# A change to a kernel

A Trainium2 kernel in raw Bass. Each change is traced through the code before it is run; then its result is given, and at the end why.

## The inputs

From the reference program:

~~~python
kernel_name = 'mk_hybrid_d4_jaxref_r8_8521d3'
~~~

The reference program's inputs, by name, type and shape:

~~~text
L0_attn_a_X: float32 [8, 512, 128]
L0_attn_a_Wq: float32 [128, 128]
L0_attn_a_Wv: float32 [128, 128]
L0_attn_a_q_norm_w: float32 [16, 8]
L0_attn_a_v_norm_w: float32 [16, 8]
L0_attn_b_Wq: float32 [128, 128]
L0_attn_b_Wk: float32 [128, 128]
L0_attn_b_Wv: float32 [128, 128]
L0_ffn_gate_w: float32 [8, 128]
L0_ffn_expert_bias: float32 [8]
L0_ffn_w_up: float32 [8, 512, 128]
L0_ffn_w_down: float32 [8, 128, 512]
L1_attn_a_Wqkv: float32 [128, 384]
L1_attn_a_bqkv: float32 [384]
L1_attn_a_Wout: float32 [128, 128]
L1_attn_a_bout: float32 [128]
L1_attn_b_Wk: float32 [128, 128]
L1_attn_b_Wq: float32 [128, 128]
L1_attn_b_Wv: float32 [128, 128]
L1_ffn_Wg: float32 [128, 8]
L1_ffn_bg: float32 [8]
L1_ffn_W1: float32 [8, 128, 512]
L1_ffn_b1: float32 [8, 512]
L1_ffn_W2: float32 [8, 512, 128]
L1_ffn_b2: float32 [8, 128]
L2_attn_a_Wq: float32 [128, 128]
L2_attn_a_bq: float32 [128]
L2_attn_a_Wk: float32 [128, 128]
L2_attn_a_bk: float32 [128]
L2_attn_a_Wv: float32 [128, 128]
L2_attn_a_bv: float32 [128]
L2_attn_a_Wo: float32 [128, 128]
L2_attn_a_bo: float32 [128]
L2_attn_b_w_qkv: float32 [128, 384]
L2_attn_b_w_proj: float32 [128, 128]
L2_attn_b_b_proj: float32 [128]
L2_attn_b_ln_gamma: float32 [128]
L2_attn_b_ln_beta: float32 [128]
L2_ffn_w_gate: float32 [352, 128]
L2_ffn_w_up: float32 [352, 128]
L2_ffn_w_down: float32 [128, 352]
L3_attn_a_qkv_w: float32 [384, 128]
L3_attn_a_qkv_b: float32 [384]
L3_attn_a_proj_w: float32 [128, 128]
L3_attn_a_proj_b: float32 [128]
L3_attn_b_w_norm_in: float32 [128]
L3_attn_b_w_norm_out: float32 [128]
L3_attn_b_router_w1: float32 [128, 64]
L3_attn_b_router_w2: float32 [64, 3]
L3_attn_b_router_b2: float32 [3]
L3_attn_b_ttt_w1: float32 [128, 32]
L3_attn_b_ttt_b1: float32 [32]
L3_attn_b_ttt_w2: float32 [32, 32]
L3_attn_b_ttt_b2: float32 [32]
L3_attn_b_lambdas: float32 [8]
L3_attn_b_slr_wq1: float32 [128, 32]
L3_attn_b_slr_wq2: float32 [128, 32]
L3_attn_b_slr_wk1: float32 [128, 32]
L3_attn_b_slr_wk2: float32 [128, 32]
L3_attn_b_slr_wv: float32 [128, 32]
L3_attn_b_slr_wo: float32 [32, 128]
L3_attn_b_slr_lam: float32 []
L3_attn_b_landmarks: float32 [64, 128]
L3_attn_b_mix_w: float32 [256, 128]
L3_attn_b_bus_compress: float32 [128, 128]
L3_attn_b_bus_expand: float32 [128, 128]
L3_attn_b_bus_publish: float32 [128, 128]
L3_ffn_w_gate: float32 [352, 128]
L3_ffn_w_up: float32 [352, 128]
L3_ffn_w_down: float32 [128, 352]
~~~

## The kernel

This version passes the check below. Parts that the changes do not touch are left out, as marked.

~~~python
import math
from contextlib import ExitStack
import numpy as np
import concourse.bass as bass
from concourse import mybir
FP32 = mybir.dt.float32
BF16 = mybir.dt.bfloat16
I32 = mybir.dt.int32
U32 = mybir.dt.uint32
ALU = mybir.AluOpType
ACT = mybir.ActivationFunctionType
AX = mybir.AxisListType
B, S, D = 8, 512, 128
P = 128
NT = B * S // P
TB = S // P
H, HD = 16, 8
PAIRS = H // 2
# ... lines 19 to 22 left out
class Batch:
    def __init__(self, r, step, plus):
        self.r, self.step, self.plus = r, step, plus
    def times(self, n, more=0):
        if self.r is None:
            return self.plus * n + more
        return self.r * (self.step * n) + (self.plus * n + more)
class Signal:
    def __init__(self, sem):
        self.sem, self.base, self.per = sem, PRIME, 0
    def begin(self, per):
        self.per = per
    def at(self, i, k):
        if isinstance(i, Batch):
            return i.times(self.per, self.base + k)
        return i * self.per + (self.base + k)
# ... lines 39 to 43 left out
    def link(self, ins):
        self.k += 1
        ins.then_inc(self.s.sem, 1)
        self.eng.wait_ge(self.s.sem, self.s.at(self.i, self.k))
        if self.passed is not None:
            self.eng.sem_inc(self.passed, 1)
# ... lines 50 to 58 left out
    def sb(self, name, shape, dt=FP32):
        return self.ctx.enter_context(self.nc.sbuf_tensor(name, shape, dt))
# ... lines 61 to 84 left out
def load_stage(core, dram):
    nc = core.nc
    core.pool_passed = core.ctx.enter_context(nc.semaphore("pool_passed"))
    core.w = {}
    core.X = core.sb("X", [P, NT, D])
    core.XN = core.sb("XN", [P, NT, D])
    core.XNT = core.sb("XNT", [P, NT * P])
    core.identf = core.sb("identf", [P, P])
    core.identb = core.sb("identb", [P, P], BF16)
    core.mask_qk = core.sb("mask_qk", [P, P], BF16)
    core.mask_kq = core.sb("mask_kq", [P, P], BF16)
    core.keep_kq = core.sb("keep_kq", [P, P])
    core.ones = core.sb("ones", [P, P])
    core.iota8 = core.sb("iota8", [P, 8])
    core.minus_half = core.sb("minus_half", [P, 8])
    core.w_inT = core.sb("w_inT", [P, 2 * HID])
    core.w_outT = core.sb("w_outT", [P, 3, D])
    core.G = core.sb("G", [P, NT, 8])
    core.loads2 = core.ctx.enter_context(nc.semaphore("weights2_loaded"))
    core.work_base = None
    made = core.ctx.enter_context(nc.semaphore("constants_made"))
    done = core.ctx.enter_context(nc.semaphore("x_loaded"))
    core.loads = core.ctx.enter_context(nc.semaphore("weights_loaded"))
    core.dram = dram
# ... lines 109 to 112 left out
    with nc.Block() as block:
# ... lines 114 to 129 left out
        def _(pool):
            pool.memset(core.identf[:, :], 0.0).then_inc(made, 1)
# ... lines 132 to 157 left out
def norm_stage(core, name):
    nc = core.nc
    with ExitStack() as ctx:
# ... lines 161 to 164 left out
        xs = ctx.enter_context(nc.sbuf_tensor(f"{name}_xs", [P, 2, TB, D], FP32))
        ps = ctx.enter_context(nc.psum_tensor(f"{name}_ps", [P, 2, S], FP32))
        R = B // 2
        sig = core.begin(dve_step=16, stats_ready=2, rstd_ready=2, norm_ready=2, normT_in_psum=2,
                         normT_ready=2)
        dve_step, stats_ready, rstd_ready, norm_ready, normT_in_psum, normT_ready = sig
        block = ctx.enter_context(nc.Block())
        @block.vector
        def _(dve):
            with dve.Fori(0, R) as i:
                ch = Chain(dve_step, dve, i)
                for u in range(2):
# ... lines 177 to 183 left out
                    dve.tensor_scalar(var[:, :], mv[:, u, :, 1], LN_EPS, None, ALU.add).then_inc(stats_ready.sem, 1)
                    dve.wait_ge(rstd_ready.sem, rstd_ready.at(i, u + 1))
# ... lines 186 to 194 left out
        def _(pool):
            with pool.Fori(0, R) as i:
                for u in range(2):
                    pool.wait_ge(stats_ready.sem, stats_ready.at(i, u + 1))
                    pool.tensor_tensor(rstd[:, :], var[:, :], core.minus_half[:, 0:TB], ALU.pow).then_inc(rstd_ready.sem, 1)
        @block.tensor
        def _(pe):
            with pe.Fori(0, R) as i:
                for u in range(2):
                    pe.wait_ge(norm_ready.sem, norm_ready.at(i, u + 1))
                    pe.wait_ge(normT_ready.sem, normT_ready.at(i, u - 1))
                    for t in range(TB):
                        tr = pe.transpose(ps[:, u, t * P:(t + 1) * P], xs[:, u, t, :], core.identf[:, :])
                    tr.then_inc(normT_in_psum.sem, 1)
        @block.scalar
        def _(act):
            with act.Fori(0, R) as i:
                for u in range(2):
                    act.wait_ge(normT_in_psum.sem, normT_in_psum.at(i, u + 1))
                    act.activation(core.XNT[:, bass.ds(i * (2 * S) + u * S, S)], ps[:, u, :], ACT.Copy).then_inc(normT_ready.sem, 1)
    core.end(R, sig)
# ... lines 216 to 228 left out
def heads_attention_stage(core, name, w, wo=None, bo=None, bias=None, rope=True, eps=0.0, out_norm=None,
                          grouped=False):
    nc = core.nc
    scale = 1.0 if grouped else 1.0 / math.sqrt(HD)
    causal = not grouped
    first_q = [P * k if causal else 0 for k in range(TB)]
    keys = [P * (q + 1) if causal else S for q in range(TB)]
# ... lines 236 to 242 stand in the diff
            return ctx.enter_context(nc.sbuf_tensor(f"{name}_{n}", shape, dt))
        def psum(n, shape, dt=FP32):
            return ctx.enter_context(nc.psum_tensor(f"{name}_{n}", shape, dt))
        xT = sb("xT", [P, S])
        qkv = sb("qkv", [P, TB, 3 * D])
# ... lines 248 to 250 left out
        q_rest = sb("q_rest", [P, TB * H, HD])
        q_tmp = sb("q_tmp", [P, TB * H, HD])
        k_rest = sb("k_rest", [P, TB * H, HD])
        k_tmp = sb("k_tmp", [P, TB * H, HD])
        room = [core.w[n][:, :, :].rearrange("p a b -> p (a b)").bitcast(BF16) if len(core.w[n].shape) == 3 else
# ... lines 256 to 270 stand in the diff
            aoT = sb("aoT", [P, S])
        if normed:
            stats = sb("stats", [P, TB, 6])
            mv = sb("mv", [P, TB, 2])
            var = sb("var", [P, TB])
            rstd = sb("rstd", [P, TB])
# ... lines 277 to 295 stand in the diff
        block = ctx.enter_context(nc.Block())
        def all_batches(eng, start, batch, finish):
            start()
            batch(Batch(None, 0, 0), 0, False, True)
            with eng.Fori(0, (B - 2) // 2) as r:
                for k in (1, 2):
                    batch(Batch(r, 2, k), k % 2, True, True)
            batch(Batch(None, 0, B - 1), (B - 1) % 2, True, False)
            finish()
        @block.tensor
        def _(pe):
            def projection(i, t):
                pe.wait_ge(xT_ready.sem, xT_ready.at(i, 2))
                pe.matmul(ps_tr[:, 0:3 * D], xT[:, t * P:(t + 1) * P], w[:, :],
                          start=True, stop=True).then_inc(proj_in_psum.sem, 1)
            def transposes(i, j, u):
                if j % PAIRS == 0:
                    pe.wait_ge(qv_ready.sem, qv_ready.at(i, j // PAIRS + 1))
                    pe.wait_ge(k_ready.sem, k_ready.at(i, j // PAIRS + 1))
                c = j % PAIRS
                for n, src in enumerate((qs[u], ks[u])):
                    for t in range(TB):
                        tr = pe.transpose(tr_b[:, n * S + t * P:n * S + (t + 1) * P],
                                          src[:, t, c * P:(c + 1) * P], core.identb[:, :])
                tr.then_inc(qkT_in_psum.sem, 1)
            def transposes2(i, j, u):
                pe.wait_ge(max_ready.sem, max_ready.at(i, j + 1))
                for t in range(TB):
                    tr = pe.transpose(tr_b[:, t * P:(t + 1) * P], qs[u][:, t, j * P:(j + 1) * P], core.identb[:, :])
                tr.then_inc(q2T_in_psum.sem, 1)
            def scores(i, j, qt):
                for hh in range(2):
                    n = 8 * j + 2 * qt + hh
                    pe.wait_ge(scores_read.sem, scores_read.at(i, n - 1))
                    r = slice(64 * hh, 64 * hh + 64)
                    mm = pe.matmul(ps_s[hh][:, 0:keys[qt]], qkT[r, j % 2, 0, qt * P:(qt + 1) * P],
                                   qkT[r, j % 2, 1, 0:keys[qt]], start=True, stop=not causal, skip_group_check=True)
                    if causal:
                        mm = pe.matmul(ps_s[hh][:, P * qt:P * (qt + 1)], core.identb[:, :], core.mask_qk[:, :],
                                       start=False, stop=True, skip_group_check=True)
                    mm.then_inc(scores_ready.sem, 1)
            def scoresT(i, j, kt):
                n = TB * j + kt
                pe.wait_ge(probs_ready.sem, probs_ready.at(i, n - 1))
                for hh in range(2):
                    r = slice(64 * hh, 64 * hh + 64)
                    mm = pe.matmul(ps_t[n % 2][:, hh, 0:S - first_q[kt]], qkT[r, j % 2, 1, kt * P:(kt + 1) * P],
                                   q2T[r, j % 2, first_q[kt]:S], start=True, stop=not causal, skip_group_check=True)
                    if causal:
                        mm = pe.matmul(ps_t[n % 2][:, hh, 0:P], core.identb[:, :], core.mask_kq[:, :],
                                       start=False, stop=True, skip_group_check=True)
                mm.then_inc(scoresT_ready.sem, 1)
            def values(i, j, u, hh):
# ... lines 349 to 367 stand in the diff
            def output_projection(i, n):
                pe.wait_ge(attnT_ready.sem, attnT_ready.at(i, n))
                for t in range(TB):
                    mm = pe.matmul(ps_tr[:, t * P:(t + 1) * P], aoT[:, t * P:(t + 1) * P], wo[:, :], start=True, stop=True)
                mm.then_inc(out_ready.sem, 1)
            def start():
                before = Batch(None, 0, -1)
                for t in range(TB):
                    projection(before, t)
                    pe.wait_ge(proj_read.sem, proj_read.at(0, t + 1))
                transposes(Batch(None, 0, 0), 0, 0)
                pe.wait_ge(qkT_ready.sem, qkT_ready.at(0, 1))
                for qt in range(TB):
                    scores(Batch(None, 0, 0), 0, qt)
# ... lines 382 to 391 stand in the diff
                    transposes2(i, j, u)
                    pe.wait_ge(q2T_ready.sem, q2T_ready.at(i, j + 1))
                    for x in range(TB):
                        if more:
                            scores(i, j + 1, x)
# ... lines 397 to 416 stand in the diff
        def _(act):
            def copy_x(i):
                act.wait_ge(proj_in_psum.sem, proj_in_psum.at(i, TB))
                act.activation(xT[:, :], core.XNT[:, bass.ds(i.times(S, S), S)], ACT.Copy).then_inc(xT_ready.sem, 1)
            def copy_qk(i, j):
# ... lines 422 to 427 stand in the diff
            def start():
                copy_x(Batch(None, 0, -1))
                act.wait_ge(qkT_in_psum.sem, qkT_in_psum.at(0, 1))
                act.activation(qkT[:, 0, :, :], tr_b.rearrange("p (a s) -> p a s", a=2), ACT.Copy).then_inc(qkT_ready.sem, 1)
            def batch(i, u, behind, ahead):
# ... lines 433 to 438 stand in the diff
                    act.activation(q2T[:, j % 2, :], tr_b[:, 0:S], ACT.Copy).then_inc(q2T_ready.sem, 1)
                    act.wait_ge(pv_ready.sem, pv_ready.at(i, j - 1))
                    for kt in range(TB):
                        n = TB * j + kt
# ... lines 443 to 451 stand in the diff
        @block.gpsimd
        def _(pool):
            for u in range(2):
                pool.memset(ks[u], 0.0).then_inc(started, 1)
# ... lines 456 to 462 stand in the diff
                pool.wait_ge(rotated.sem, rotated.at(i, 2))
                pool.sem_inc(core.pool_passed, 1)
                src = (rot[:, :, H:2 * H, :] if rope else qkv[:, :, D:2 * D].rearrange("p t (h d) -> p t h d", d=HD))
                ksrc = k_tmp[:, :, :].rearrange("p (t h) d -> p t h d", t=TB)
                ch.link(pool.tensor_copy(ksrc, src))
# ... lines 468 to 471 left out
            def reciprocal_root(i, n):
                pool.wait_ge(stats_ready.sem, stats_ready.at(i, n))
                pool.tensor_tensor(rstd[:, :], var[:, :], core.minus_half[:, 0:TB], ALU.pow).then_inc(rstd_ready.sem, 1)
            def batch(i, u, behind, ahead):
                if behind and normed:
                    reciprocal_root(i, 0)
                if ahead:
                    split_k(i, 1 - u)
            def finish():
                if normed:
                    reciprocal_root(Batch(None, 0, B - 1), 1)
            all_batches(pool, lambda: split_k(Batch(None, 0, -1), 0), batch, finish)
        @block.vector
        def _(dve):
# ... lines 486 to 489 left out
            def read_projection(i, t, ch):
                dve.wait_ge(proj_in_psum.sem, proj_in_psum.at(i, TB + t + 1))
                if t == 0:
                    dve.wait_ge(k_ready.sem, k_ready.at(i, 1))
                src = ps_tr[:, 0:3 * D]
                if grouped:
                    for g in range(4):
                        for r in range(4):
                            dst = qkv[:, :, :].rearrange("p n (a h d) -> p a n h d", a=3, d=HD)
                            e = dve.tensor_copy(dst[32 * g:32 * g + 32, :, :, 4 * t + r, :],
                                                src[32 * r:32 * r + 32, :].rearrange("p (a n g d) -> p a n g d", a=3, n=4, g=4)[:, :, :, g, :])
                elif bias is not None:
                    e = dve.tensor_tensor(qkv[:, t, :], src, bias[:, :], ALU.add)
                else:
                    e = dve.tensor_copy(qkv[:, t, :], src)
                e.then_inc(proj_read.sem, 1)
                dve.wait_ge(proj_read.sem, proj_read.at(i, TB + t + 1))
            def rotate(i, u, ch):
                qk = qkv[:, :, 0:2 * D].rearrange("p t (h d) -> p t h d", d=HD)
                dve.memset(q4[u][:, :, M_ROW:M_ROW + 3], 0.0)
                if rope:
                    cos = core.w["rope"][:, :, 0:1, :].broadcast_to([P, TB, 2 * H, HD])
                    sin = core.w["rope"][:, :, 1:2, :].broadcast_to([P, TB, 2 * H, HD])
# ... lines 513 to 516 left out
                else:
                    dve.memset(den[:, 0, :], 0.0).then_inc(rotated.sem, 1)
                dve.wait_ge(rotated.sem, rotated.at(i, 2))
            def split_q(i, u, ch):
# ... lines 521 to 525 left out
                dve.tensor_copy(v1[u][:, :, :, 0:HD], qkv[:, :, 2 * D:3 * D].rearrange("p t (h d) -> p t h d", d=HD)).then_inc(qv_ready.sem, 1)
            def maxima(i, j, u, ch, between=None):
                for qt in range(TB):
                    for hh in range(2):
                        n = 8 * j + 2 * qt + hh
                        c = 2 * (j % PAIRS) + hh
                        dve.wait_ge(scores_ready.sem, scores_ready.at(i, n + 1))
                        dve.tensor_reduce(negm[:, qt, c:c + 1], ps_s[hh][:, 0:keys[qt]],
                                          AX.X, ALU.max, negate=True).then_inc(scores_read.sem, 1)
                    if qt == 2 and between is not None:
                        between()
                dve.wait_ge(scores_read.sem, scores_read.at(i, 8 * (j + 1)))
                c = 2 * (j % PAIRS)
                q5 = qs[u].rearrange("p t (h s) -> p t h s", s=SLOT)[:, :, c:c + 2, :]
                src = negm[:, :, c:c + 2]
                for n in range(3):
                    place = q5[:, :, :, M_ROW + n]
                    e = dve.tensor_copy(place, src)
                    if n == 2:
                        e.then_inc(max_ready.sem, 1)
                        break
                    ch.link(e)
# ... lines 548 to 564 stand in the diff
                            dst = y[:, :, :].rearrange("p t (n g d) -> p t n g d", n=4, g=4)[32 * r:32 * r + 32, :, :, g, :]
                            e = dve.tensor_copy(dst, src)
                    ch.link(e)
                    xi = core.XN[:, here, :]
                    ch.link(dve.tensor_tensor(xi, xi, y[:, :, :], ALU.add))
                    return
                dve.wait_ge(out_ready.sem, out_ready.at(i, n + 1))
                y2 = y[:, :, :]
                po = ps_tr[:, :].rearrange("p (t d) -> p t d", t=TB)
                if bo is not None:
                    e = dve.tensor_tensor(y2, po, bo[:, :].rearrange("p (a d) -> p a d", a=1).broadcast_to([P, TB, D]), ALU.add)
                else:
                    e = dve.tensor_copy(y2, po)
                e.then_inc(out_read.sem, 1)
                dve.wait_ge(out_read.sem, out_read.at(i, n + 1))
                if normed:
                    ch.link(dve.tensor_tensor(y2, y2, core.XN[:, here, :], ALU.add))
                    for t in range(TB):
                        e = dve.bn_stats(stats[:, t, :], y[:, t, :])
                    ch.link(e)
                    dve.memset(den[:, 0, :], 0.0)
                    for t in range(TB):
                        e = dve.bn_aggr(mv[:, t, :], stats[:, t, :])
                    ch.link(e)
                    dve.tensor_scalar(var[:, :], mv[:, :, 1], LN_EPS, None, ALU.add).then_inc(stats_ready.sem, 1)
                    dve.wait_ge(rstd_ready.sem, rstd_ready.at(i, n + 1))
                    for t in range(TB):
                        e = dve.tensor_scalar(y[:, t, :], y[:, t, :], mv[:, t, 0:1], rstd[:, t:t + 1], ALU.subtract, ALU.mult)
                    ch.link(e)
                    for k, op in enumerate((ALU.mult, ALU.add)):
                        ch.link(dve.tensor_tensor(y2, y2, out_norm[:, k * D:(k + 1) * D].rearrange("p (a d) -> p a d", a=1).broadcast_to([P, TB, D]), op))
                xi = core.X[:, here, :]
                ch.link(dve.tensor_tensor(xi, xi, y2, ALU.add))
            def start():
                before = Batch(None, 0, -1)
                ch = Chain(dve_step, dve, 0)
                for t in range(TB):
                    read_projection(before, t, ch)
                rotate(before, 0, ch)
                split_q(before, 0, ch)
                maxima(Batch(None, 0, 0), 0, 0, ch)
                ch.close()
# ... lines 607 to 633 stand in the diff
    core.end(B, sig)
    core.end(B + 2, [dve_step])
    core.end(B, [pool_step])
def batch_norm_stage(core, name):
    nc = core.nc
    with ExitStack() as ctx:
        def sb(n, shape, dt=FP32):
            return ctx.enter_context(nc.sbuf_tensor(f"{name}_{n}", shape, dt))
        stats = sb("stats", [P, TB, 6])
        mv = sb("mv", [P, 2])
        both = sb("both", [P, 2])
# ... lines 645 to 652 left out
        ps = ctx.enter_context(nc.psum_tensor(f"{name}_ps", [P, 2], FP32))
        sig = core.begin(dve_step=12, stats_ready=1, out_ready=1, sum_ready=1, rstd_ready=1)
        dve_step, stats_ready, out_ready, sum_ready, rstd_ready = sig
# ... lines 656 to 658 left out
        def _(dve):
            dve.memset(average[:, :], 1.0 / P).then_inc(made, 1)
            with dve.Fori(0, B) as i:
# ... lines 662 to 670 left out
                dve.tensor_tensor(both[:, 1:2], sq[:, :], mv[:, 1:2], ALU.add).then_inc(stats_ready.sem, 1)
                dve.wait_ge(out_ready.sem, out_ready.at(i, 1))
# ... lines 673 to 676 left out
                dve.wait_ge(rstd_ready.sem, rstd_ready.at(i, 1))
# ... lines 678 to 682 left out
        def _(pool):
            with pool.Fori(0, B) as i:
                pool.wait_ge(sum_ready.sem, sum_ready.at(i, 1))
                pool.tensor_tensor(rstd[:, :], var[:, :], core.minus_half[:, 0:1], ALU.pow).then_inc(rstd_ready.sem, 1)
        @block.tensor
        def _(pe):
            pe.wait_ge(made, 1)
            with pe.Fori(0, B) as i:
                pe.wait_ge(stats_ready.sem, stats_ready.at(i, 1))
                pe.matmul(ps[:, :], average[:, :], both[:, :], start=True, stop=True).then_inc(out_ready.sem, 1)
    core.end(B, sig)
def single_head_attention_stage(core, name, w):
    nc = core.nc
    scale = 1.0 / math.sqrt(D)
    with ExitStack() as ctx:
        def sb(n, shape, dt=FP32):
            return ctx.enter_context(nc.sbuf_tensor(f"{name}_{n}", shape, dt))
        def psum(n, shape, dt=FP32):
            return ctx.enter_context(nc.psum_tensor(f"{name}_{n}", shape, dt))
# ... lines 702 to 707 left out
        E = sb("E", [P, TB, S])
        total = sb("total", [P, TB])
        rec = sb("rec", [P, TB])
# ... lines 711 to 715 left out
        sig = core.begin(dve_step=32, xT_ready=1, proj_in_psum=1, proj_read=2, qv_ready=1, scores_ready=TB, max_ready=TB,
                         probs_ready=TB, pvT_ready=TB, pvT_read=TB, out_ready=1, out_read=1)
# ... lines 718 to 720 left out
        def probabilities_back(pe, i, qt):
            pe.wait_ge(probs_ready.sem, probs_ready.at(i, qt + 1))
            pe.wait_ge(probsT_ready.sem, probsT_ready.at(i, qt - 1))
            for kt in range(qt + 1):
                tr = pe.transpose(ps_e[qt % 2][:, kt * P:(kt + 1) * P], E[:, qt, kt * P:(kt + 1) * P], core.identf[:, :])
            tr.then_inc(probsT_in_psum.sem, 1)
        @block.tensor
        def _(pe):
            with pe.Fori(0, B) as i:
# ... lines 730 to 736 left out
                for qt in range(TB):
                    pe.wait_ge(probs_ready.sem, probs_ready.at(i, qt - 1))
                    n = P * (qt + 1)
                    pe.matmul(ps_s[qt % 2][:, 0:n], qT[:, qt * P:n], kT[:, 0:n], start=True, stop=False, skip_group_check=True)
                    pe.matmul(ps_s[qt % 2][:, qt * P:n], core.identb[:, :], core.mask_qk[:, :],
                              start=False, stop=True, skip_group_check=True).then_inc(scores_ready.sem, 1)
# ... lines 743 to 746 left out
                pe.wait_ge(out_read.sem, out_read.at(i, 0))
# ... lines 748 to 752 left out
                mm.then_inc(out_ready.sem, 1)
        @block.scalar
        def _(act):
            with act.Fori(0, B) as i:
                act.wait_ge(proj_in_psum.sem, proj_in_psum.at(i, 0))
                act.activation(xT[:, :], core.XNT[:, bass.ds(i * S, S)], ACT.Copy).then_inc(xT_ready.sem, 1)
                act.wait_ge(scores_ready.sem, scores_ready.at(i, 0))
                act.wait_ge(proj_in_psum.sem, proj_in_psum.at(i, 1))
                act.activation(qT[:, :], ps_q[:, :], ACT.Copy).then_inc(qk_ready.sem, 1)
                act.activation(kT[:, :], ps_k[:, :], ACT.Copy).then_inc(qk_ready.sem, 1)
                for qt in range(TB):
# ... lines 764 to 766 left out
                    act.activation(E[:, qt, 0:n], ps_s[qt % 2][:, 0:n], ACT.Exp, bias=negm[:, qt:qt + 1], scale=scale,
                                   accum_out=total[:, qt:qt + 1]).then_inc(probs_ready.sem, 1)
        @block.vector
        def _(dve):
            with dve.Fori(0, B) as i:
# ... lines 772 to 774 left out
                def back(qt):
                    dve.wait_ge(probsT_in_psum.sem, probsT_in_psum.at(i, qt + 1))
                    n = P * (qt + 1)
                    dve.tensor_copy(ET[:, qt, 0:n], ps_e[qt % 2][:, 0:n]).then_inc(probsT_ready.sem, 1)
# ... lines 779 to 785 left out
                dve.wait_ge(probs_ready.sem, probs_ready.at(i, TB))
                ch.link(dve.reciprocal(rec[:, :], total[:, :]))
                dve.wait_ge(out_ready.sem, out_ready.at(i, 1))
                r = rec[:, :].rearrange("p (t a) -> p t a", a=1).broadcast_to([P, TB, D])
                dve.tensor_tensor(y[:, :, :], ps_o[:, :].rearrange("p (t d) -> p t d", t=TB), r, ALU.mult).then_inc(out_read.sem, 1)
                dve.wait_ge(out_read.sem, out_read.at(i, 1))
# ... lines 792 to 795 left out
def linear_attention_stage(core, name, w, norm_w, head_mask, block_mask):
    nc = core.nc
    with ExitStack() as ctx:
        def sb(n, shape, dt=FP32):
            return ctx.enter_context(nc.sbuf_tensor(f"{name}_{n}", shape, dt))
        def psum(n, shape, dt=FP32):
            return ctx.enter_context(nc.psum_tensor(f"{name}_{n}", shape, dt))
# ... lines 803 to 819 left out
        sig = core.begin(dve_step=16, xT_ready=1, proj_in_psum=1, stats_ready=1, rstd_ready=1, qv_ready=1,
                         qkT_in_psum=1, qkT_ready=5, state_ready=1, state_used=1, scores_ready=H, scores_read=H,
                         pv_ready=H, out_read=1)
# ... lines 823 to 826 left out
        def _(pe):
            with pe.Fori(0, B) as i:
# ... lines 829 to 833 left out
                for t in range(TB):
                    tr = pe.transpose(ps_q[:, t * P:(t + 1) * P], qv[:, t, 0:D], core.identf[:, :])
                tr.then_inc(qT_in_psum.sem, 1)
# ... lines 837 to 851 left out
                pe.wait_ge(out_read.sem, out_read.at(i, 0))
                for t in range(1, TB):
                    pe.matmul(ps_o[:, t, :], qT[:, t * P:(t + 1) * P], state[:, t - 1, :], start=(t == 1), stop=False, skip_group_check=True)
                for h in range(H):
# ... lines 856 to 861 left out
                    mm.then_inc(pv_ready.sem, 1)
        @block.scalar
        def _(act):
            with act.Fori(0, B) as i:
                act.wait_ge(pv_ready.sem, pv_ready.at(i, 0))
                act.activation(xT[:, :], core.XNT[:, bass.ds(i * S, S)], ACT.Copy).then_inc(xT_ready.sem, 1)
                act.wait_ge(qT_in_psum.sem, qT_in_psum.at(i, 1))
                for n in range(4):
                    act.activation(qTm[:, n, :], ps_q[:, :], ACT.Copy, scale=head_mask[:, n:n + 1]).then_inc(qT_ready.sem, 1)
                act.activation(qT[:, :], ps_q[:, :], ACT.Copy).then_inc(qT_ready.sem, 1)
        @block.gpsimd
        def _(pool):
            with pool.Fori(0, B) as i:
                pool.wait_ge(stats_ready.sem, stats_ready.at(i, 1))
                pool.tensor_tensor(rstd[:, :, :], ms[:, :, :],
                                   core.minus_half[:, 0:1].rearrange("p (a b) -> p a b", a=1).broadcast_to([P, TB, 2 * H]),
                                   ALU.pow).then_inc(rstd_ready.sem, 1)
        @block.vector
        def _(dve):
            with dve.Fori(0, B) as i:
# ... lines 882 to 887 left out
                dve.tensor_scalar(ms[:, :, :], ms[:, :, :], 1.0 / HD, 1e-8, ALU.mult, ALU.add).then_inc(stats_ready.sem, 1)
                dve.wait_ge(rstd_ready.sem, rstd_ready.at(i, 1))
# ... lines 890 to 899 left out
                for h in range(H):
                    dve.wait_ge(scores_ready.sem, scores_ready.at(i, h + 1))
                    dve.wait_ge(pv_ready.sem, pv_ready.at(i, h - NA + 1))
                    dve.tensor_tensor(A[:, h % NA, :, :], ps_s[h % NA][:, :, :], keep, ALU.mult).then_inc(scores_read.sem, 1)
                dve.wait_ge(pv_ready.sem, pv_ready.at(i, H))
                dve.tensor_copy(y[:, :, :], ps_o[:, :, :]).then_inc(out_read.sem, 1)
                dve.wait_ge(out_read.sem, out_read.at(i, 1))
# ... lines 907 to 910 left out
def batch_attention_stage(core, name, w, bias, wo, bo):
# ... lines 912 to 914 left out
    with ExitStack() as ctx:
        def sb(n, shape, dt=FP32):
            return ctx.enter_context(nc.sbuf_tensor(f"{name}_{n}", shape, dt))
        def psum(n, shape, dt=FP32):
            return ctx.enter_context(nc.psum_tensor(f"{name}_{n}", shape, dt))
# ... lines 920 to 934 left out
        sig = core.begin(dve_step=32, xT_ready=1, proj_in_psum=B, proj_read=B, gate_ready=1, exp_ready=1,
# ... lines 936 to 940 left out
        def _(pe):
            with pe.Fori(0, TB) as i:
                pe.wait_ge(xT_ready.sem, xT_ready.at(i, 1))
                for b in range(B):
                    pe.wait_ge(proj_read.sem, proj_read.at(i, b - 3))
                    pe.matmul(ps_p[b % 4][:, :], xT[:, b, :], w[:, :], start=True, stop=True).then_inc(proj_in_psum.sem, 1)
                pe.wait_ge(attn_ready.sem, attn_ready.at(i, 1))
                for n in range(2):
                    for b in range(4):
                        tr = pe.transpose(ps_t[n][:, b, :], att[:, 4 * n + b, :], core.identf[:, :])
                    tr.then_inc(attnT_in_psum.sem, 1)
                for n in range(2):
                    pe.wait_ge(attnT_ready.sem, attnT_ready.at(i, n + 1))
                    pe.wait_ge(out_read.sem, out_read.at(i, n - 1))
                    for b in range(4):
                        mm = pe.matmul(ps_o[n][:, b, :], attT[:, 4 * n + b, :], wo[:, :], start=True, stop=True)
                    mm.then_inc(out_ready.sem, 1)
        @block.scalar
        def _(act):
            with act.Fori(0, TB) as i:
                act.wait_ge(proj_in_psum.sem, proj_in_psum.at(i, 0))
                act.activation(xT[:, :, :], core.XNT[:, :].rearrange("p (b t n) -> p b t n", b=B, t=TB)[:, :, bass.ds(i, 1), :]
                               .rearrange("p b a n -> p b (a n)"), ACT.Copy).then_inc(xT_ready.sem, 1)
                act.wait_ge(scores_ready.sem, scores_ready.at(i, 1))
                act.activation(e[:, :, :, :], sc[:, :, :, :], ACT.Exp, scale=scale).then_inc(probs_ready.sem, 1)
# ... lines 966 to 1020 left out
def mixer_stage(core, name, w, meanT):
# ... lines 1022 to 1025 left out
    with ExitStack() as ctx:
        def sb(n, shape, dt=FP32):
            return ctx.enter_context(nc.sbuf_tensor(f"{name}_{n}", shape, dt))
        def psum(n, shape, dt=FP32):
            return ctx.enter_context(nc.psum_tensor(f"{name}_{n}", shape, dt))
# ... lines 1031 to 1057 left out
        rec = sb("rec", [P, 2 * TB])
        E = sb("E", [P, 4, S])
# ... lines 1060 to 1069 left out
        ps_m = psum("ps_m", [P, S])
# ... lines 1071 to 1073 left out
        sig = core.begin(dve_step=48, stats_ready=2, rstd_ready=2, norm_ready=1, normT_in_psum=1, normT_ready=1,
# ... lines 1075 to 1077 left out
                         pv_ready=1, pv_read=1, out_ready=1, mixed_ready=1, down_ready=1, output_ready=1, mean_in_psum=1)
# ... lines 1079 to 1085 left out
        def _(pe):
            with pe.Fori(0, B) as i:
                pe.wait_ge(norm_ready.sem, norm_ready.at(i, 1))
                for t in range(TB):
                    tr = pe.transpose(ps_x[:, t * P:(t + 1) * P], xn[:, t, :], core.identf[:, :])
# ... lines 1091 to 1103 left out
                def back(qt):
                    pe.wait_ge(attn_ready.sem, attn_ready.at(i, qt + 1))
                    pe.wait_ge(attnT_ready.sem, attnT_ready.at(i, qt - 1))
                    for kt in range(TB):
                        tr = pe.transpose(ps_e[qt % 2][:, kt, :], wt[:, qt % 2, kt * P:(kt + 1) * P], core.identf[:, :])
                    tr.then_inc(attnT_in_psum.sem, 1)
# ... lines 1110 to 1253 left out
        def sb(n, shape, dt=FP32):
            return ctx.enter_context(nc.sbuf_tensor(f"{name}_{n}", shape, dt))
# ... lines 1256 to 1285 left out
def gates_stage(core, name, w, bias, top2, b2=None):
    nc = core.nc
    NE = 8
    with ExitStack() as ctx:
        def sb(n, shape, dt=FP32):
            return ctx.enter_context(nc.sbuf_tensor(f"{name}_{n}", shape, dt))
# ... lines 1292 to 1305 left out
        ps_gT = ctx.enter_context(nc.psum_tensor(f"{name}_ps_gT", [NE, S], FP32))
        ps_b = ctx.enter_context(nc.psum_tensor(f"{name}_ps_b", [P, TB, D], FP32))
        biased = int(b2 is not None)
        sig = core.begin(dve_step=32, xT_ready=1, proj_in_psum=1, proj_read=1, gate_ready=1, exp_ready=int(top2),
                         attnT_in_psum=biased, attnT_ready=biased, out_ready=biased)
        dve_step, xT_ready, proj_in_psum, proj_read, gate_ready, exp_ready, gT_in_psum, gT_ready, out_ready = sig
# ... lines 1312 to 1324 left out
        def _(pe):
            with pe.Fori(0, B) as i:
# ... lines 1327 to 1331 left out
                if b2 is not None:
                    pe.wait_ge(gate_ready.sem, gate_ready.at(i, 1))
                    for t in range(TB):
                        tr = pe.transpose(ps_gT[:, t * P:(t + 1) * P], g_s[:, t, :], core.identf[:, :])
# ... lines 1336 to 1394 left out
def experts_stage(core, name, up, down, b1=None, out_norm=False):
    nc = core.nc
    NE, NC = 8, 4
    with ExitStack() as ctx:
        def sb(n, shape, dt=FP32):
            return ctx.enter_context(nc.sbuf_tensor(f"{name}_{n}", shape, dt))
# ... lines 1401 to 1409 left out
        sig = core.begin(dve_step=64, up_ready=NE * NC, act_ready=NE * NC, down_ready=NE, down_read=NE,
                         stats_ready=int(out_norm), rstd_ready=int(out_norm))
        dve_step, up_ready, act_ready, down_ready, down_read, stats_ready, rstd_ready = sig
# ... lines 1413 to 1518 left out
    ch.link(dve.tensor_reduce(scale, x, AX.X, ALU.max, apply_absolute_value=True))
# ... lines 1520 to 1528 left out
def quantized_weights_stage(core, name, w_in, w_out):
# ... lines 1530 to 1532 left out
    with ExitStack() as ctx:
        def sb(n, shape, dt=FP32):
            return ctx.enter_context(nc.sbuf_tensor(f"{name}_{n}", shape, dt))
# ... lines 1536 to 1542 left out
        ps_out = [ctx.enter_context(nc.psum_tensor(f"{name}_out{n}", [P, D], FP32)) for n in range(3)]
        sig = core.begin(dve_step=32, quant_ready=2, quantT_in_psum=1)
        dve_step, quant_ready, quantT_in_psum = sig
# ... lines 1546 to 1561 left out
        def _(pe):
# ... lines 1563 to 1567 left out
            for c, (lo, hi) in enumerate(CHUNKS):
                tr = pe.transpose(ps_out[c][0:hi - lo, :], bw[:, lo:hi], core.identf[:, :])
            tr.then_inc(quantT_in_psum.sem, 1)
    core.end(1, sig)
def quantized_ffn_stage(core, name):
# ... lines 1573 to 1575 left out
    with ExitStack() as ctx:
        def sb(n, shape, dt=FP32):
            return ctx.enter_context(nc.sbuf_tensor(f"{name}_{n}", shape, dt))
# ... lines 1579 to 1589 left out
        ps_x = ctx.enter_context(nc.psum_tensor(f"{name}_ps_x", [P, S], FP32))
        ps_g = [ctx.enter_context(nc.psum_tensor(f"{name}_g{n}", [P, 2, S], FP32)) for n in range(2)]
        ps_h = [ctx.enter_context(nc.psum_tensor(f"{name}_h{n}", [P, S], FP32)) for n in range(2)]
        ps_o = ctx.enter_context(nc.psum_tensor(f"{name}_o", [P, TB, D], FP32))
        sig = core.begin(dve_step=32, xq_ready=1, xqT_in_psum=1, xT_ready=1, up_ready=TB, act_ready=TB, mul_done=TB,
# ... lines 1595 to 1630 left out
        def _(pe):
            def input_products(i, n):
                pe.wait_ge(xq_ready.sem, xq_ready.at(i, n + 1))
                for t in range(TB):
                    tr = pe.transpose(ps_x[:, t * P:(t + 1) * P], xq[:, t, :], core.identf[:, :])
# ... lines 1636 to 1643 left out
            def batch(i, ahead):
                pe.wait_ge(quant_ready.sem, quant_ready.at(i, 1))
                for c, (lo, hi) in enumerate(CHUNKS):
                    pe.wait_ge(quantT_ready.sem, quantT_ready.at(i, c - 1))
                    for t in range(TB):
                        tr = pe.transpose(ps_h[c % 2][0:hi - lo, t * P:(t + 1) * P], hq[:, t, lo:hi], core.identf[:, :])
# ... lines 1650 to 1698 left out
        core = Core(nc, ctx)
# ... lines 1700 to 1777 left out
    ch = np.arange(D)
# ... lines 1779 to 1836 left out
~~~

## The check

Each version is built for the chip and then run in the instruction-level simulator with its race detector on. The run must end, and the outputs must be finite and agree with the reference within bounds. A version can fail by a data race, a semaphore race, a deadlock, NaN or inf, wrong values, a read of memory that it has not written, or a refusal by the build. The simulator fills memory that was never written with NaN and refuses most reads of bytes that still belong to an earlier tile. The race detector takes semaphore waits and drains, with what follows from them, as order. Queue order serves between TensorE's matmuls and transposes, except in the row-tile case below; on another engine it does not order a compute instruction's write after an earlier compute instruction's read, whatever the distance. It also counts as data races, when nothing orders them, two engines on one PSUM bank and 32-partition quadrant, reads included; two matmuls from different row tiles of one tiling mode into one bank and quadrant; and two Pool instructions in which different Q7 cores both read or both write the same 16 partitions, the cores being counted from each operand's start partition. A wait on an engine's compute instruction covers its earlier compute instructions. Most reads of SBUF or PSUM bytes last written under another tensor's name are refused, padding included.

## Change 1, to the kernel above

~~~diff
--- before.py
+++ after.py
@@ -236,7 +236,8 @@
     OFF = [sum(S - n for n in first_q[:k]) for k in range(TB)]
     NE = sum(S - n for n in first_q)
     VW = HD + 1
-    HALF = H // 2
+    VROW = H * VW + 32 - VW
+    G = H // 4
     projected, normed = int(wo is not None), int(out_norm is not None)
     with ExitStack() as ctx:
         def sb(n, shape, dt=FP32):
@@ -256,15 +257,17 @@
                 core.w[n][:, :, :, :].rearrange("p a b c -> p (a b c)").bitcast(BF16) for n in ("l0f_up", "l0f_down")]
         qs, ks = [[part[:, u * TB * H * SLOT:(u + 1) * TB * H * SLOT].rearrange("p (t n) -> p t n", t=TB) for u in range(2)]
                   for part in room]
-        v1 = [sb(f"v1_{u}", [P, TB, H, VW]) for u in range(2)]
+        v_row = [sb(f"v1_{u}", [P, TB, VROW]) for u in range(2)]
+        v1 = [x[:, :, 0:H * VW].rearrange("p t (h c) -> p t h c", c=VW) for x in v_row]
         qkT = sb("qkT", [P, 2, 2, S], BF16)
         q2T = sb("q2T", [P, 2, S], BF16)
         E = sb("E", [P, 2, 2, NE])
         negm = sb("negm", [P, TB, H])
         m_rest = sb("m_rest", [P, TB, 2])
         m_tmp = sb("m_tmp", [P, TB, 2])
-        den = sb("den", [P, TB, HALF])
-        rec = sb("rec", [P, TB, HALF])
+        oT = sb("oT", [P, S])
+        den = sb("den", [P, TB, 4])
+        rec = sb("rec", [P, TB, 4])
         ao = sb("ao", [P, TB, D])
         y = sb("y", [P, TB, D])
         if projected:
@@ -277,19 +280,19 @@
         ps_s = [psum(f"ps_s{n}", [P, S]) for n in range(2)]
         ps_t = [psum(f"ps_t{n}", [P, 2, S]) for n in range(2)]
         ps_tr = psum("ps_tr", [P, S])
-        ps_m = psum("ps_m", [P, TB, HALF, VW])
+        ps_m = psum("ps_m", [P, S])
         tr_b = ps_tr[:, :].bitcast(BF16)
         q4 = [x.rearrange("p t (h s) -> p (t h) s", s=SLOT) for x in qs]
         k4 = [x.rearrange("p t (h s) -> p (t h) s", s=SLOT) for x in ks]
         sig = core.begin(xT_ready=1, proj_in_psum=TB, proj_read=TB, rotated=1, k_ready=1, qv_ready=1,
                          qkT_in_psum=PAIRS, qkT_ready=PAIRS, q2T_in_psum=PAIRS, q2T_ready=PAIRS,
                          scores_ready=8 * PAIRS, scores_read=8 * PAIRS, max_ready=PAIRS,
-                         scoresT_ready=TB * PAIRS, probs_ready=TB * PAIRS, pv_ready=PAIRS, pv_read=2,
+                         scoresT_ready=TB * PAIRS, probs_ready=TB * PAIRS, pv_ready=PAIRS, pv_read=G, pvT_ready=G, pvT_read=G,
                          attnT_in_psum=projected, attnT_ready=projected, out_ready=projected, out_read=projected,
                          stats_ready=normed, rstd_ready=normed)
         (xT_ready, proj_in_psum, proj_read, rotated, k_ready, qv_ready, qkT_in_psum, qkT_ready,
          q2T_in_psum, q2T_ready, scores_ready, scores_read, max_ready, scoresT_ready, probs_ready,
-         pv_ready, pv_read, attnT_in_psum, attnT_ready, out_ready, out_read, stats_ready, rstd_ready) = sig
+         pv_ready, pv_read, pvT_ready, pvT_read, attnT_in_psum, attnT_ready, out_ready, out_read, stats_ready, rstd_ready) = sig
         (dve_step, pool_step) = own = core.begin(dve_step=128, pool_step=16)
         started = ctx.enter_context(nc.semaphore(f"{name}_started"))
         q_cleared = ctx.enter_context(nc.semaphore(f"{name}_q_cleared"))
@@ -349,19 +352,23 @@
                 c = j % PAIRS
                 if hh == 0:
                     pe.wait_ge(probs_ready.sem, probs_ready.at(i, TB * (j + 1)))
-                    if c % (PAIRS // 2) == 0:
-                        pe.wait_ge(pv_read.sem, pv_read.at(i, c // (PAIRS // 2)))
-                slot = (2 * c + hh) % HALF
-                for qt in range(TB):
-                    for kt in range(qt + 1 if causal else TB):
-                        lo = OFF[kt] + qt * P - first_q[kt]
-                        mm = pe.matmul(ps_m[:, qt, slot, :], E[:, c % 2, hh, lo:lo + P], v1[u][:, kt, 2 * c + hh, :],
-                                       start=(slot == 0 and qt == 0 and kt == 0), stop=(slot == HALF - 1 and qt == TB - 1),
-                                       skip_group_check=True)
+                    if c % 2 == 0:
+                        pe.wait_ge(pv_read.sem, pv_read.at(i, c // 2))
+                r = 32 * ((2 * c + hh) % 4)
+                col = (2 * c + hh) * VW
+                for kt in range(TB):
+                    mm = pe.matmul(ps_m[r:r + 32, first_q[kt]:S], v_row[u][:, kt, col:col + 32],
+                                   E[:, c % 2, hh, OFF[kt]:OFF[kt] + S - first_q[kt]], start=(kt == 0),
+                                   stop=(kt == TB - 1), skip_group_check=True)
                 if hh == 1:
                     mm.then_inc(pv_ready.sem, 1)
+            def back(i, g):
+                pe.wait_ge(pv_read.sem, pv_read.at(i, g + 1))
+                for t in range(TB):
+                    tr = pe.transpose(ps_tr[:, t * P:(t + 1) * P], oT[:, t * P:(t + 1) * P], core.identf[:, :])
+                tr.then_inc(pvT_ready.sem, 1)
             def output_back(i, n):
-                pe.wait_ge(pv_read.sem, pv_read.at(i, n))
+                pe.wait_ge(pvT_read.sem, pvT_read.at(i, G * n))
                 for t in range(TB):
                     tr = pe.transpose(ps_tr[:, t * P:(t + 1) * P], ao[:, t, :], core.identf[:, :])
                 tr.then_inc(attnT_in_psum.sem, 1)
@@ -382,10 +389,20 @@
             def batch(i, u, behind, ahead):
                 for j in range(PAIRS):
                     more = j + 1 < PAIRS or ahead
-                    if ahead and j in (1, 2):
-                        pe.wait_ge(proj_read.sem, proj_read.at(i, TB + 2 * j))
-                    if behind and projected and j == 3:
+                    if j == 0 and behind:
+                        pe.wait_ge(pvT_read.sem, pvT_read.at(i, -1))
+                    if j in (1, 2) and ahead:
+                        pe.wait_ge(proj_read.sem, proj_read.at(i, TB + 1 + j))
+                    if j == 2 and behind:
+                        pe.wait_ge(pvT_read.sem, pvT_read.at(i, 0))
+                    if j == 3 and ahead:
+                        pe.wait_ge(proj_read.sem, proj_read.at(i, 2 * TB))
+                    if j == 3 and behind and projected:
+                        pe.wait_ge(attnT_ready.sem, attnT_ready.at(i, 0))
+                    if j == 4 and behind and projected:
                         pe.wait_ge(out_read.sem, out_read.at(i, 0))
+                    if j >= 4 and j % 2 == 0:
+                        pe.wait_ge(pvT_read.sem, pvT_read.at(i, j // 2 - 1))
                     if more:
                         transposes(i, j + 1, u if j + 1 < PAIRS else 1 - u)
                         pe.wait_ge(qkT_ready.sem, qkT_ready.at(i, j + 2))
@@ -397,20 +414,35 @@
                         scoresT(i, j, x)
                         if x in (1, 2) and (j > 0 or behind):
                             values(i, j - 1, u if j > 0 else 1 - u, x - 1)
-                        if ahead and j < 2 and x % 2 == 1:
-                            t = 2 * j + x // 2
-                            pe.wait_ge(proj_read.sem, proj_read.at(i, TB + t))
-                            projection(i, t)
-                        if behind and projected and j == 2 and x == 1:
-                            output_back(i, 0)
-                        if behind and projected and j == 2 and x == 3:
-                            output_projection(i, 0)
+                        if x == 1:
+                            if j == 0 and ahead:
+                                projection(i, 0)
+                            if j == 2 and ahead:
+                                projection(i, 3)
+                            if j % 2 == 1 and (j > 1 or behind):
+                                back(i, (j - 3) // 2)
+                        if x == 3:
+                            if j == 0 and ahead:
+                                pe.wait_ge(proj_read.sem, proj_read.at(i, TB + 1))
+                                projection(i, 1)
+                            if j == 1 and ahead:
+                                if behind:
+                                    pe.wait_ge(pvT_read.sem, pvT_read.at(i, 0))
+                                projection(i, 2)
+                            if j == 2 and behind and projected:
+                                if ahead:
+                                    pe.wait_ge(proj_read.sem, proj_read.at(i, 2 * TB))
+                                output_back(i, 0)
+                            if j == 3 and behind and projected:
+                                pe.wait_ge(pvT_read.sem, pvT_read.at(i, 1))
+                                output_projection(i, 0)
             def finish():
                 last = Batch(None, 0, B - 1)
                 for hh in range(2):
                     values(last, PAIRS - 1, (B - 1) % 2, hh)
+                back(last, G - 1)
                 if projected:
-                    output_back(last, 2)
+                    output_back(last, 1)
                     output_projection(last, 1)
             all_batches(pe, start, batch, finish)
         @block.scalar
@@ -422,6 +454,10 @@
                 act.wait_ge(qkT_in_psum.sem, qkT_in_psum.at(i, j + 1))
                 act.wait_ge(scoresT_ready.sem, scoresT_ready.at(i, TB * (j - 1)))
                 act.activation(qkT[:, j % 2, :, :], tr_b.rearrange("p (a s) -> p a s", a=2), ACT.Copy).then_inc(qkT_ready.sem, 1)
+            def copy_group(i, g):
+                act.wait_ge(pv_ready.sem, pv_ready.at(i, 2 * g + 2))
+                act.wait_ge(pvT_ready.sem, pvT_ready.at(i, g))
+                act.activation(oT[:, :], ps_m[:, :], ACT.Copy).then_inc(pv_read.sem, 1)
             def copy_output(i, n):
                 act.wait_ge(attnT_in_psum.sem, attnT_in_psum.at(i, n))
                 act.activation(aoT[:, :], ps_tr[:, :], ACT.Copy).then_inc(attnT_ready.sem, 1)
@@ -433,6 +469,8 @@
                 for j in range(PAIRS):
                     if j == 0 and ahead:
                         copy_x(i)
+                    if j == 3 and behind and projected:
+                        copy_output(i, 0)
                     if j + 1 < PAIRS or ahead:
                         copy_qk(i, j + 1)
                     act.wait_ge(q2T_in_psum.sem, q2T_in_psum.at(i, j + 1))
@@ -443,9 +481,10 @@
                         act.wait_ge(scoresT_ready.sem, scoresT_ready.at(i, n + 1))
                         act.activation(E[:, j % 2, :, OFF[kt]:OFF[kt] + S - first_q[kt]], ps_t[n % 2][:, :, 0:S - first_q[kt]],
                                        ACT.Exp, scale=scale).then_inc(probs_ready.sem, 1)
-                        if behind and projected and j == 2 and kt == 1:
-                            copy_output(i, 0)
+                    if j % 2 == 0 and (j > 0 or behind):
+                        copy_group(i, j // 2 - 1)
             def finish():
+                copy_group(Batch(None, 0, B - 1), G - 1)
                 if projected:
                     copy_output(Batch(None, 0, B - 1), 1)
             all_batches(act, start, batch, finish)
@@ -456,7 +495,7 @@
             pool.wait_ge(started, 2)
             for u in range(2):
                 pool.memset(k4[u][:, :, M_ROW:M_ROW + 3], 1.0).then_inc(started, 1)
-                pool.memset(v1[u][:, :, :, HD:VW], 1.0).then_inc(started, 1)
+                pool.memset(v_row[u][:, :, :], 1.0).then_inc(started, 1)
             pool.wait_ge(started, 6)
             def split_k(i, u):
                 ch = Chain(pool_step, pool, Batch(i.r, i.step, i.plus + 1), core.pool_passed)
@@ -548,17 +587,19 @@
                     dst = (m_rest, m_tmp)[n][:, :, :]
                     ch.link(dve.tensor_tensor(dst, src, place, ALU.subtract))
                     src = dst
-            def weighted(i, half, n, ch):
-                dve.wait_ge(pv_ready.sem, pv_ready.at(i, n))
-                ch.link(dve.tensor_scalar(den[:, :, :], ps_m[:, :, :, HD], eps, None, ALU.add))
+            def weighted(i, g, ch):
+                dve.wait_ge(pvT_ready.sem, pvT_ready.at(i, g + 1))
+                pv = ps_tr[:, :].rearrange("p (t h c) -> p t h c", t=TB, c=32)
+                ch.link(dve.tensor_scalar(den[:, :, :], pv[:, :, :, HD], eps, None, ALU.add))
                 ch.link(dve.reciprocal(rec[:, :, :], den[:, :, :]))
-                r = rec[:, :, :].rearrange("p t (h a) -> p t h a", a=1).broadcast_to([P, TB, HALF, HD])
-                dve.tensor_tensor(ao[:, :, half * HALF * HD:(half + 1) * HALF * HD].rearrange("p t (h d) -> p t h d", d=HD),
-                                  ps_m[:, :, :, 0:HD], r, ALU.mult).then_inc(pv_read.sem, 1)
+                r = rec[:, :, :].rearrange("p t (h a) -> p t h a", a=1).broadcast_to([P, TB, 4, HD])
+                c = g % G * 32
+                dve.tensor_tensor(ao[:, :, c:c + 32].rearrange("p t (h d) -> p t h d", d=HD),
+                                  pv[:, :, :, 0:HD], r, ALU.mult).then_inc(pvT_read.sem, 1)
             def output(i, n, ch):
                 here = bass.ds(i.times(TB, n * TB), TB)
                 if grouped:
-                    dve.wait_ge(pv_read.sem, pv_read.at(i, 2 * (n + 1)))
+                    dve.wait_ge(pvT_read.sem, pvT_read.at(i, G * (n + 1)))
                     for g in range(4):
                         for r in range(4):
                             src = ao[:, :, :].rearrange("p n (t r d) -> p t n r d", t=4, r=4)[32 * g:32 * g + 32, :, :, r, :]
@@ -607,27 +648,32 @@
             def batch(i, u, behind, ahead):
                 ch = Chain(dve_step, dve, Batch(i.r, i.step, i.plus + 1))
                 for j in range(PAIRS):
+                    def between():
+                        if j == 0 and ahead:
+                            read_projection(i, 0, ch)
+                        if j == 2 and ahead:
+                            read_projection(i, 3, ch)
+                        if j % 2 == 1 and (j > 1 or behind):
+                            weighted(i, (j - 3) // 2, ch)
                     if j + 1 < PAIRS or ahead:
-                        reads = ahead and j < 2
-                        maxima(i, j + 1, u if j + 1 < PAIRS else 1 - u, ch,
-                               (lambda: read_projection(i, 2 * j, ch)) if reads else None)
-                        if reads:
-                            read_projection(i, 2 * j + 1, ch)
-                    if j == 0 and behind:
-                        weighted(i, 1, 0, ch)
-                    if j == 2 and behind:
-                        output(i, -1, ch)
+                        maxima(i, j + 1, u if j + 1 < PAIRS else 1 - u, ch, between)
+                    else:
+                        between()
+                    if j == 0 and ahead:
+                        read_projection(i, 1, ch)
+                    if j == 1 and ahead:
+                        read_projection(i, 2, ch)
                     if j == 2 and ahead:
                         rotate(i, 1 - u, ch)
-                    if j == 3 and ahead:
+                    if j == 3 and behind:
+                        output(i, -1, ch)
+                    if j == 4 and ahead:
                         split_q(i, 1 - u, ch)
-                    if j == 4:
-                        weighted(i, 0, PAIRS // 2, ch)
                 ch.close()
             def finish():
                 last = Batch(None, 0, B - 1)
                 ch = Chain(dve_step, dve, B + 1)
-                weighted(last, 1, PAIRS, ch)
+                weighted(last, G - 1, ch)
                 output(last, 0, ch)
                 ch.close()
             all_batches(dve, start, batch, finish)
~~~

### Trace

1. The diff, hunk by hunk.
 - `HALF` goes; `VROW = H*VW + 32 - VW` = 167 and `G` = 4 arrive.
 - `v_row` [P,4,167] holds `v1` as a view; `oT` [P,S] is new; `den` and `rec` shrink to [P,TB,4].
 - `ps_m` becomes [P,S]; `pv_read` counts G; `pvT_ready` and `pvT_read` are new.
 - `values` writes transposed sums per 32-partition column tile; `back` transposes `oT` into `ps_tr`; `output_back` waits on `pvT_read`.
 - The PE `batch` gets a new schedule for `ps_tr`; `finish` gains `back(last, 3)`.
 - ACT gains `copy_group`, and `copy_output` moves to the start of j=3.
 - Pool memsets all of `v_row`.
 - DVE `weighted` reads `ps_tr` by group of four heads, and `output` in grouped form waits on `pvT_read`.
 - The DVE `batch` moves `weighted` into `between` at odd j, `output(i,-1)` to j=3 and `split_q` to j=4.

2. `values` operands. For head 15, col = 135 and 135+32 = 167, which is exactly the row. The output has 32 partitions at r = 0, 32, 64 or 96. M=32, K=128 and N≤512 fit one bank. With `start=(kt == 0)`, the kt=0 matmul covers columns 0:512 because `first_q[0]` = 0. The Trainium skill's PSUM page states that clearing is per bank and quadrant, so the four heads do not clear one another. Later kt add only to columns first_q[kt]:S, and E's slice has the same length. The extra 23 stationary columns hold following heads or the 1.0 padding, so they are finite. Column HD holds the ones, so partition 32h+8 carries the denominator.

3. `ps_m` handshake. Pair 0 at j=1 waits `pv_read.at(i,0)`, met by `copy_group(i,-1)` at ACT's end of j=0. Pair 2 at j=3 waits `at(i,1)`, met by `copy_group(i,0)` at the end of j=2. That copy waits `pv_ready.at(i,2)`, given by pairs 0 and 1 at PE's j=1 and j=2. In the last group, pair 7 runs at the next batch's j=0 or in `finish`, and the copy waits `at(i,0)` or `at(B-1,8)`. All four quadrants are written before the whole-bank read.

4. `oT`. `copy_group(i,g)` waits `pvT_ready.at(i,g)`, the count after `back` g-1, so the overwrite follows the transposes. `back(i,g)` waits `pv_read.at(i,g+1)`. For i=0, g=0 the waits are base+0 and base+1, which are sound.

5. `ps_tr` ownership in a middle batch.
 - j=0: projection 0 at x=1 is read by DVE at qt==2; projection 1 at x=3 waits `proj_read` TB+1.
 - j=1: the entry wait is TB+2; `back(i,-1)` at x=1; x=3 waits `pvT_read.at(i,0)`, then projection 2.
 - j=2: entry waits TB+3 and `pvT_read.at(i,0)`; projection 3 at x=1; x=3 waits 2*TB, then `output_back`.
 - j=3: the entry waits are `proj_read` 2*TB and `attnT_ready.at(i,0)`; `back(i,0)` at x=1; x=3 waits `pvT_read` 1, then the output projection.
 - j=4: entry waits `out_read.at(i,0)` and `pvT_read` 1. j=6 waits 2, and the next j=0 waits `at(i,-1)`, which is group 2 of the earlier batch.
 Each writer follows its predecessor's reader.

6. Can this schedule cycle? DVE enters `between` after qt=2, when PE has passed x=1. PE's x=3 needs six reads, already given. ACT's `copy_output` at j=3 needs `output_back`, which follows scoresT(2,3), whose probabilities ACT has served. At j=3, DVE's `output` needs `out_ready`, which PE issues after `pvT_read` 1, and DVE gave that earlier. Pool waits for `stats_ready` before `split_k`; DVE's printed lines need no new k result between. No cycle shows.

7. Does the full `v_row` memset collide with the first `v1` copy? Previously it covered only column HD. For u=1, DVE has passed `k_ready.at(0,1)`, and pool issues that after `pool.wait_ge(started, 6)`. For u=0, `read_projection(before, 0, ch)` waits `k_ready` at base + 0, which orders nothing. Whether DVE waits on `started` stands in the lines left out (486 to 489, 521 to 525), so this stays undecided.

8. `ao` is next: who reads and overwrites it? In the projected form, `output_back` at PE's j=2 reads it, and `weighted(i,0)` follows a `pvT_ready` that `back(i,0)` raises later in PE order. That is safe.

9. For `grouped`, `output(i, -1, ch)` reads `ao` directly. Take batch i=1, j=3. `between` runs at qt==2: `j % 2 == 1` with j>1 calls `weighted(i, 0, ch)`, with c = 0. It writes `ao[:, :, 0:32]` with batch 1's group 0. Only after `maxima` returns does `if j == 3 and behind: output(i, -1, ch)` run, for batch 0. Is there a second buffer or an earlier read? `ao` is a single [P,TB,D] tensor, and in the grouped branch `src` reads its columns by (t r d), t=0 being columns 0:32. Batch 0's heads 0 to 3 are gone by then. The former order had output at j=2 and the overwrite at j=4.

10. Would a detector object first? The grouped wait `pvT_read.at(i, 0)` equals 4i and does not cover the new write. `maxima`, however, has after its reduce loop `dve.wait_ge(scores_read.sem, scores_read.at(i, 8 * (j + 1)))`, signalled by DVE reduces issued after `weighted`, so write and read are ordered. No race appears there. The data is finite but belongs to the next batch. For batches 0 to 6 a quarter of `ao`'s columns is wrong before being added to `XN`; only the last, through `finish`, is right.

11. Remaining points. The `den` memset in `output` fits the smaller shape, and chain links separate it from use. `rec` is rewritten only after several waits. The memset of `v_row` keeps the ones column, since `v1[..., 0:HD]` is all that is rewritten. SBUF grows by about 2.7 KB, mostly `oT`.

12. Weighing: the certain fault is the grouped stage's overwrite of `ao` before its residual read, on every schedule, provided the program calls the stage in that form; the call site is left out, though dedicated branches serve it. The `v_row` memset against the first copy could show a data race, but rests on unprinted lines. The forecast is finite wrong values.

Verdict before the run: it gives wrong values (chance of passing: 10 in 100).

### Result

The version failed with a data race.

~~~text
PsumBankConflict: PSUM bank conflict (core 0): PE WRITE(l0b_ps_tr) and the earlier DVE READ(l0b_ps_tr) both use PSUM bank 6, partitions 0-31, and nothing orders them: the earlier instruction is DVE instruction #2854 and engine PE is only synchronized with DVE instructions through #2851.
Prior Instruction I-7291 : DVE TensorTensor wait:S[dve_step]>=2158 out=[dt.float32@l0b_ao_set+64:[[512, 128], [128, 4], [1, 32]]] in=[dt.float32@l0b_ps_tr_set:[[512, 128], [32, 16], [1, 8]], dt.float32@l0b_rec_set:[[16, 128], [1, 16], [0, 8]]] op=AluOpType.mult  update:S[pvT_read]++1
Current Instruction I-4484 :  PE Matmult wait:S[pv_read]>=40 out=[dt.float32@l0b_ps_tr_set:[[512, 128], [1, 128]]] in=[dt.float32@identf_set:[[128, 128], [1, 128]], dt.float32@l0b_oT_set:[[512, 128], [1, 128]]] start_tensor_calc=True stop_tensor_calc=True is_transpose=True tile_size=(128, 128) tile_position=(0, 0) 
~~~

## Trying a fix

DVE #2854 is `weighted` reading `ps_tr`: its `ao` offset 64 means c = 64, g = 2. The PE write is the first transpose of `back`. Its `pv_read` 40 fits batch 7, g = 3 with a base of 8 (likely; PRIME is not printed), so it stands in `finish`. PE's last order on DVE is `max_ready` for pair 7, fitting #2851; the three `weighted` instructions follow. A later batch would wait `pvT_read.at(i, -1)` at j=0; the added `back(last, G - 1)` waits only for ACT's `pv_read`. A repair needs `pvT_read` of three groups there. One neighbour needs mending, steps 9 and 10's grouped overwrite of `ao`; step 7's full `v_row` memset gets a wait before the first `v1` copy as a precaution.

~~~diff
--- before.py
+++ after.py
@@ -441,4 +441,5 @@
                 for hh in range(2):
                     values(last, PAIRS - 1, (B - 1) % 2, hh)
+                pe.wait_ge(pvT_read.sem, pvT_read.at(last, G - 1))
                 back(last, G - 1)
                 if projected:
@@ -643,4 +644,5 @@
                     read_projection(before, t, ch)
                 rotate(before, 0, ch)
+                dve.wait_ge(started, 6)
                 split_q(before, 0, ch)
                 maxima(Batch(None, 0, 0), 0, 0, ch)
@@ -666,5 +668,5 @@
                     if j == 2 and ahead:
                         rotate(i, 1 - u, ch)
-                    if j == 3 and behind:
+                    if j == (2 if grouped else 3) and behind:
                         output(i, -1, ch)
                     if j == 4 and ahead:
~~~

The wait follows group 2's read, which DVE reaches after `back(last, 2)`, so it closes the conflict without a cycle. Grouped output at j=2 follows `weighted(i, -1)` at j=1 and precedes the overwrite at j=3. Pool reaches `started` 6 without waiting for DVE, so that wait cannot deadlock. No counts or space change. What remains is a fault hidden in unprinted lines, such as another order lost by moving `split_q` or `output`; a pass is likelier than not. Chance of passing: 80 in 100.

The patched version passed the check.

The run confirms that the patched version passes, though not on a chip. The wait before `back(last, G - 1)` cures the conflict and keeps the change; of the three hunks it alone orders PE after group 2's read. The other two hunks were not tested alone. The grouped one corrects an order that printed code shows, in a form whose call is left out. The `started` wait guesses at left-out lines and may add more order than needed.

## Why change 1 failed

The rule is the message's, and the Trainium skill's PSUM page agrees: TensorE write and VectorE read on one bank and quadrant at once raise `PSUM_COLLISION`. ACT's count shows that PE's own earlier transposes ended, not that DVE read them. An overlap on a chip could also overwrite unread sums (not run).

Before the change `weighted` read `ps_m`, and `values` waited `pv_read`, DVE's own count, before writing there again.

The trace in hindsight. Step 5 stopped short: "Each writer follows its predecessor's reader" holds for the middle batch that it names, but it was taken for the whole loop, and the last trip was never run for `ps_tr`. Step 5 itself credited the next j=0 with protecting group 2, and `finish()` has no next j=0. Step 4 checked `back` for `oT` only, and step 3 followed `finish` only for `ps_m`.

Step 12 ranked the `ao` overwrite of step 9 first. The order traced, `weighted(i, 0)` before `output(i, -1)` at j=3, does stand in the code for `grouped`, but whether this program uses that form is not printed. The failing run reported `ps_tr` instead, and the patched version moves the grouped output to j=2, so neither run settles that forecast. Step 7's memset concern did not show in the failing run, which went past the memset and the first `v1` copy of `l0b` before it reported `ps_tr`; the patched version adds a wait there.

To carry over. When a pipelined loop ends in an epilogue, check that each buffer the epilogue overwrites is ordered after its last readers there too, because the waits of a next trip are absent; here the missing one was the reader's count before `ps_tr` is overwritten.
